# A change to a kernel

A Trainium2 kernel in raw Bass. Each change is traced through the code before it is run; then its result is given, and at the end why.

## The inputs

From the reference program:

~~~python
kernel_name = 'mk_prb_d1_jaxref_r8_848171'
_drawn_inputs = setup_inputs
def setup_inputs(seed: int=0):
    np.random.seed(seed)
    _w = jnp.asarray
    def _L0_attn_setup():
        import jax, jax.numpy as jnp
        import numpy as np
        HIDDEN = 512
        HEAD_DIM = 128
        N_Q_HEADS = 32
        N_KV_HEADS = 8
        SLIDING_WINDOW = 128
        ROPE_THETA = 10000.0
        BATCH, SEQ = (1, 256)
        def _rope(t, pos):
            d = t.shape[-1]
            half = d // 2
            inv_freq = ROPE_THETA ** (-jnp.arange(half, dtype=jnp.float32) / half)
            ang = pos[:, None].astype(jnp.float32) * inv_freq[None, :]
            cos = jnp.cos(ang)[None, :, None, :]
            sin = jnp.sin(ang)[None, :, None, :]
            t1, t2 = (t[..., :half], t[..., half:])
            return jnp.concatenate([t1 * cos - t2 * sin, t1 * sin + t2 * cos], axis=-1)
        key = jax.random.key(seed)
        ks = jax.random.split(key, 5)
        w_scale = HIDDEN ** (-0.5)
        return {'x': jax.random.normal(ks[0], (BATCH, SEQ, HIDDEN), jnp.float32), 'wq': jax.random.normal(ks[1], (HIDDEN, N_Q_HEADS * HEAD_DIM), jnp.float32) * w_scale, 'wk': jax.random.normal(ks[2], (HIDDEN, N_KV_HEADS * HEAD_DIM), jnp.float32) * w_scale, 'wv': jax.random.normal(ks[3], (HIDDEN, N_KV_HEADS * HEAD_DIM), jnp.float32) * w_scale, 'wo': jax.random.normal(ks[4], (N_Q_HEADS * HEAD_DIM, HIDDEN), jnp.float32) * w_scale}
    _L0_attn_in = _L0_attn_setup()
    def _L0_ffn_setup():
        import jax, jax.numpy as jnp
        import numpy as np
        H, FF = (512, 1792)
        B, S = (4, 256)
        key = jax.random.key(seed)
        ks = jax.random.split(key, 7)
        x = jax.random.normal(ks[0], (B, S, H), dtype=jnp.float32)
        gate_t = jax.random.randint(ks[1], (FF, H), -1, 2, dtype=jnp.int32)
        up_t = jax.random.randint(ks[2], (FF, H), -1, 2, dtype=jnp.int32)
        down_t = jax.random.randint(ks[3], (H, FF), -1, 2, dtype=jnp.int32)
        gate_s = jax.random.uniform(ks[4], (FF,), jnp.float32, 0.01, 0.1)
        up_s = jax.random.uniform(ks[5], (FF,), jnp.float32, 0.01, 0.1)
        down_s = jax.random.uniform(ks[6], (H,), jnp.float32, 0.01, 0.1)
        return {'x': x, 'gate_t': gate_t, 'up_t': up_t, 'down_t': down_t, 'gate_s': gate_s, 'up_s': up_s, 'down_s': down_s}
    _L0_ffn_in = _L0_ffn_setup()
    _d = {'L0_attn_x': _L0_attn_in['x'], 'L0_attn_wq': _L0_attn_in['wq'], 'L0_attn_wk': _L0_attn_in['wk'], 'L0_attn_wv': _L0_attn_in['wv'], 'L0_attn_wo': _L0_attn_in['wo'], 'L0_ffn_gate_t': _L0_ffn_in['gate_t'], 'L0_ffn_up_t': _L0_ffn_in['up_t'], 'L0_ffn_down_t': _L0_ffn_in['down_t'], 'L0_ffn_gate_s': _L0_ffn_in['gate_s'], 'L0_ffn_up_s': _L0_ffn_in['up_s'], 'L0_ffn_down_s': _L0_ffn_in['down_s']}
    _x0 = _d['L0_attn_x']
    _d['L0_attn_x'] = jax.random.normal(jax.random.fold_in(jax.random.key(seed), 1), (8, 256, 512), dtype=_x0.dtype)
    del _x0
    return _d
def setup_inputs(seed=0):
    import zlib
    import numpy as np
    out = dict(_drawn_inputs(seed))
    spreads = {}
    factors = {}
    for name, (base, spread) in spreads.items():
        noise = np.random.default_rng([zlib.crc32(name.encode()), seed]).standard_normal(out[name].shape)
        drawn = base * np.exp(spread * noise) if base else spread * noise
        out[name] = jnp.asarray(drawn.astype(out[name].dtype))
    for name, factor in factors.items():
        out[name] = (out[name] * factor).astype(out[name].dtype)
    return out
~~~

## The kernel

This version passes the check below. Parts that the changes do not touch are left out, as marked.

~~~python
from contextlib import ExitStack
import concourse.bass as bass
import numpy as np
from concourse import mybir
F32 = mybir.dt.float32
F32R = mybir.dt.float32r
I32 = mybir.dt.int32
ACT = mybir.ActivationFunctionType
ALU = mybir.AluOpType
P = 128
BATCH, SEQ, HID = 8, 256, 512
TOKENS = BATCH * SEQ
FF = 1792
Q_HEADS, KV_HEADS, DH = 32, 8, 128
HALF = DH // 2
WINDOW = 128
THETA = 10000.0
EPS = 1e-5
SM_SCALE = DH ** -0.5
MASKED = -3.0e38
BIGGEST = 3.4e38
KB = HID // P
CHUNK = 512
CHUNKS = TOKENS // CHUNK
TB = CHUNK // P
G = Q_HEADS // KV_HEADS
FBLOCKS = FF // P
PAIRS = FBLOCKS // 2
TILES = TOKENS // P
K_TILE, Q_TILE, V_TILE, O_TILE = 0, 1, 1 + G, 2 + G
IN_TILES, W_TILES = 2 + G, 2 + 2 * G
RAW = 5
F_TILES = 6
# ... lines 34 to 43 left out
def block_kernel(nc, x, wq, wk, wv, wo, gate, up, down, gate_s, up_s, down_s, rope, masks, ident, out):
    with ExitStack() as ctx:
        def sem(name):
            return ctx.enter_context(nc.semaphore(name))
        def tensors(stack, **shapes):
            return [stack.enter_context(nc.sbuf_tensor(n, s, d)) for n, (s, d) in shapes.items()]
        xt_hi, xt_lo, acc, rope_sb, mask_sb, ident_sb, gs_sb, us_sb, ds_sb = tensors(
            ctx, xt_hi=([P, KB, TOKENS], F32R), xt_lo=([P, KB, TOKENS], F32R),
            acc=([P, TILES, HID], F32), rope_sb=([P, 2, SEQ], F32), mask_sb=([P, 3 * P], F32),
            ident_sb=([P, P], F32), gs_sb=([P, FBLOCKS], F32), us_sb=([P, FBLOCKS], F32),
            ds_sb=([P, HID], F32))
        with ExitStack() as ff:
            (fw_hi, fw_lo, h_hi, h_lo, fraw, gated, h32, scaled, xn, stats, moments, var_eps, rstd) = tensors(
                ff, fw_hi=([P, F_TILES, 512], F32R), fw_lo=([P, F_TILES, 512], F32R),
                h_hi=([P, 2, TOKENS], F32R), h_lo=([P, 2, TOKENS], F32R),
                fraw=([P, F_TILES, 512], I32), gated=([P, 2, CHUNK], F32), h32=([P, 2, CHUNK], F32),
                scaled=([P, 2, HID], F32), xn=([P, TB, HID], F32), stats=([P, TILES, 6], F32),
                moments=([P, TILES, 2], F32), var_eps=([P, 2, TILES], F32), rstd=([P, TILES], F32))
        (aw_hi, aw_lo, q_sb, k_sb, swap, vt_sb, v_hi, v_lo, s_late, s_early, pt_hi, pt_lo, at_hi, at_lo,
         negmax, sums, rsums, araw) = tensors(
            ctx, aw_hi=([P, W_TILES, 512], F32R), aw_lo=([P, W_TILES, 512], F32R),
# ... lines 65 to 69 left out
            negmax=([P, 2, 2 * G], F32), sums=([P, 2, 2 * G], F32), rsums=([P, 2, 2 * G], F32),
            araw=([P, RAW, 512], F32))
        bank = [ctx.enter_context(nc.psum_tensor(f"bank{i}", [P, 512], F32)) for i in range(8)]
        x_loaded = [sem(f"x_loaded{c}") for c in range(CHUNKS)]
        ident_loaded, scales_loaded, tables_loaded = sem("ident_loaded"), sem("scales_loaded"), sem("tables_loaded")
        stats_done, moments_done, eps_added = sem("stats_done"), sem("moments_done"), sem("eps_added")
        sqrt_done, rstd_done, xn_done = sem("sqrt_done"), sem("rstd_done"), sem("xn_done")
        xt_ready, xt_hi_done, xt_lo_done = sem("xt_ready"), sem("xt_hi_done"), sem("xt_lo_done")
        fraw_loaded = [sem(f"fraw_loaded{i}") for i in range(F_TILES)]
        fw_hi_done, fw_lo_done = sem("fw_hi_done"), sem("fw_lo_done")
        gate_ready, up_ready, silu_done, h32_done = sem("gate_ready"), sem("up_ready"), sem("silu_done"), sem("h32_done")
        h_hi_done, h_lo_done = sem("h_hi_done"), sem("h_lo_done")
        down_ready, down_scaled, ff_added = sem("down_ready"), sem("down_scaled"), sem("ff_added")
        araw_loaded = [sem(f"araw_loaded{i}") for i in range(RAW)]
# ... lines 84 to 92 left out
        def in_pass(r, per_pass, item, before=0):
            return r * per_pass + (item + 1 + before)
        def in_step(g, c, per_step, item, before=0):
            return g * (CHUNKS * per_step) + (c * per_step + item + 1 + before)
        def held(engine, count):
            return count if isinstance(count, int) else engine.to_reg(count)
        def tokens(c):
            return slice(c * CHUNK, (c + 1) * CHUNK)
        def f32(ap):
            return ap.bitcast(F32)
        def weight_block(w, tile, kb):
            return w[:, tile, kb * P:(kb + 1) * P]
        GU = 2 * CHUNKS
        PT_BANK = (5, 6)
        AT_BANK = 7
        block = ctx.enter_context(nc.Block())
        @block.sync
        def _(sp):
            x_v = x.rearrange("(c t p) h -> c p t h", c=CHUNKS, p=P)
            out_v = out.rearrange("(c t p) h -> c p t h", c=CHUNKS, p=P)
            sp.dma_start(acc[:, 0:TB, :], x_v[0]).then_inc(x_loaded[0], 16)
            sp.dma_start(ident_sb[:], ident).then_inc(ident_loaded, 16)
            for c in range(1, CHUNKS):
                sp.dma_start(acc[:, c * TB:(c + 1) * TB, :], x_v[c]).then_inc(x_loaded[c], 16)
            def load_ff(r, tile):
                src = (gate, up, gate, up, down, down)[tile]
                f = r * 2 + (0, 0, 1, 1, 0, 1)[tile]
                sp.dma_start(fraw[:, tile, :], src[f]).then_inc(fraw_loaded[tile], 16)
            for tile in range(F_TILES):
                load_ff(0, tile)
            for dst, src in ((gs_sb, gate_s), (us_sb, up_s)):
                sp.dma_start(dst[:], src).then_inc(scales_loaded, 16)
            sp.dma_start(ds_sb[:], down_s.partition_broadcast(P)).then_inc(scales_loaded, 16)
            sp.dma_start(rope_sb[:].rearrange("p a s -> p (a s)"), rope).then_inc(tables_loaded, 16)
            sp.dma_start(mask_sb[:], masks).then_inc(tables_loaded, 16)
            with sp.Fori(0, PAIRS - 1) as r:
                for tile in range(F_TILES):
                    sp.wait_ge(fw_lo_done, in_pass(r, F_TILES, tile))
                    load_ff(r + 1, tile)
            def load_attention(g, tile):
                slot = tile % RAW
                if tile == K_TILE:
                    src = wk[g]
                elif tile < V_TILE:
                    src = wq[g * G + (tile - Q_TILE)]
                elif tile == V_TILE:
                    src = wv[g]
                else:
                    src = wo[g * G + (tile - O_TILE)]
                sp.dma_start(araw[:, slot, :], src).then_inc(araw_loaded[slot], 16)
            for tile in range(RAW):
                load_attention(0, tile)
            for tile in range(RAW, W_TILES):
                sp.wait_ge(aw_lo_done, tile - RAW + 1)
                load_attention(0, tile)
            with sp.Fori(0, KV_HEADS - 1) as g:
                for tile in range(W_TILES):
                    sp.wait_ge(aw_lo_done, g * W_TILES + (W_TILES + tile - RAW + 1))
                    load_attention(g + 1, tile)
            for c in range(CHUNKS):
                sp.wait_ge(wo_added, in_step(KV_HEADS - 1, c, TB, TB - 1, TB))
                sp.dma_start(out_v[c], acc[:, c * TB:(c + 1) * TB, :]).then_inc(stored, 16)
            sp.wait_ge(stored, 16 * CHUNKS)
        @block.tensor
        def _(pe):
            def product(dst, w_hi, w_lo, x_hi, x_lo, first, last):
                nc.tensor.matmul(dst, w_hi, x_hi, start=first, stop=False)
                nc.tensor.matmul(dst, w_hi, x_lo, start=False, stop=False)
                return nc.tensor.matmul(dst, w_lo, x_hi, start=False, stop=last)
            pe.wait_ge(ident_loaded, 16)
            for c in range(CHUNKS):
                pe.wait_ge(xn_done, TB * (c + 1))
                for kb in range(KB):
                    n = c * KB + kb
                    if n >= 8:
                        pe.wait_ge(xt_lo_done, n - 7)
                    for t in range(TB):
                        last = nc.tensor.transpose(bank[n % 8][:, t * P:(t + 1) * P],
                                                   xn[:, t, kb * P:(kb + 1) * P], ident_sb[:])
                    last.then_inc(xt_ready, 1)
            pe.wait_ge(xt_lo_done, CHUNKS * KB)
            def gate_up(r, f, c):
                n = f * CHUNKS + c
                for which, (ready, free) in enumerate(((gate_ready, silu_done), (up_ready, h32_done))):
                    if c == 0:
                        pe.wait_ge(fw_lo_done, in_pass(r, F_TILES, 2 * f + which))
                    pe.wait_ge(free, in_pass(r, GU, n - 2, GU))
                    dst = bank[2 * which + n % 2][:]
                    for kb in range(KB):
                        last = product(dst, weight_block(fw_hi, 2 * f + which, kb),
                                       weight_block(fw_lo, 2 * f + which, kb),
                                       xt_hi[:, kb, tokens(c)], xt_lo[:, kb, tokens(c)],
                                       kb == 0, kb == KB - 1)
                    last.then_inc(ready, 1)
            def down_tile(r, m):
                c = m // TB
                if m == 0:
                    pe.wait_ge(fw_lo_done, in_pass(r, F_TILES, F_TILES - 1))
                if m % TB == 0:
                    pe.wait_ge(h_lo_done, in_pass(r, GU, CHUNKS + c, GU))
                pe.wait_ge(down_scaled, in_pass(r, TILES, m - 4, TILES))
                dst = bank[4 + m % 4][:]
                rows = slice(m * P, (m + 1) * P)
                for f in range(2):
                    last = product(dst, h_hi[:, f, rows], h_lo[:, f, rows], fw_hi[:, 4 + f, :],
                                   fw_lo[:, 4 + f, :], f == 0, f == 1)
                last.then_inc(down_ready, 1)
            with pe.Fori(0, PAIRS) as r:
                for f in range(2):
                    for c in range(CHUNKS):
                        gate_up(r, f, c)
                for m in range(TILES):
                    down_tile(r, m)
            pe.wait_ge(down_scaled, TILES * (PAIRS + 1))
            def project(g, c, j):
                if c == 0:
                    pe.wait_ge(aw_lo_done, g * W_TILES + (j + 1))
                if j >= 2:
                    pe.wait_ge(cos_done, in_step(g, c, 1 + G, j - 2))
                for kb in range(KB):
                    last = product(bank[j % 2][:], weight_block(aw_hi, j, kb), weight_block(aw_lo, j, kb),
                                   xt_hi[:, kb, tokens(c)], xt_lo[:, kb, tokens(c)], kb == 0, kb == KB - 1)
                last.then_inc(proj_ready, 1)
            def project_next(g, c, j):
                if j < 2:
# ... lines 218 to 282 left out
            def step(g, c, has_next):
                scores(g, c, 0)
                if has_next:
                    project_next(g, c, K_TILE)
                scores(g, c, 1)
                if has_next:
                    for h in range(G - 1):
                        project_next(g, c, Q_TILE + h)
                transpose_probs(g, c, 0, 0)
                transpose_probs(g, c, 0, 1)
                if has_next:
                    project_next(g, c, Q_TILE + G - 1)
                transpose_probs(g, c, 0, 2)
                attend(g, c, 0, 0)
                if has_next:
                    project_next(g, c, V_TILE)
                transpose_probs(g, c, 1, 0)
                attend(g, c, 0, 1)
                transpose_probs(g, c, 1, 1)
                transpose_probs(g, c, 1, 2)
                output(g, c, 0, 0, has_next)
                attend(g, c, 1, 0)
                output(g, c, 0, 1, has_next)
                attend(g, c, 1, 1)
                output(g, c, 1, 0, has_next)
                if has_next:
                    pe.wait_ge(vt_done, in_step(g, c + 1, 1, 0))
                    pe.wait_ge(at_done, in_step(g, c, 4, 3))
                    transpose_v()
                output(g, c, 1, 1, has_next)
# ... lines 313 to 320 left out
                step(KV_HEADS - 1, c, c < CHUNKS - 1)
        @block.scalar
        def _(act):
            for c in range(CHUNKS):
                cols = slice(c * TB, (c + 1) * TB)
                act.wait_ge(eps_added, c + 1)
                nc.scalar.activation(var_eps[:, 1, cols], var_eps[:, 0, cols], ACT.Sqrt).then_inc(sqrt_done, 1)
            for n in range(CHUNKS * KB):
                act.wait_ge(xt_ready, n + 1)
                nc.scalar.activation(xt_hi[:, n % KB, tokens(n // KB)], bank[n % 8][:],
                                     ACT.Copy).then_inc(xt_hi_done, 1)
            def split_ff(r, tile):
                act.wait_ge(fraw_loaded[tile], r * 16 + 16)
                nc.scalar.activation(fw_hi[:, tile, :], fraw[:, tile, :], ACT.Copy).then_inc(fw_hi_done, 1)
            def h_high(r, n):
                act.wait_ge(h32_done, in_pass(r, GU, n, GU))
                nc.scalar.activation(h_hi[:, n // CHUNKS, tokens(n % CHUNKS)], h32[:, n % 2, :],
                                     ACT.Copy).then_inc(h_hi_done, 1)
            def ff_pass(r, has_next):
                for n in range(GU):
                    slot_read = held(act, in_pass(r, GU, n - 2, GU))
                    ready = held(act, in_pass(r, GU, n))
                    act.wait_ge(scales_loaded, 48)
                    act.wait_ge(gate_ready, ready)
                    act.wait_ge(h32_done, slot_read)
                    f = n // CHUNKS
                    nc.scalar.activation(gated[:, n % 2, :], bank[n % 2][:], ACT.Silu,
                                         scale=gs_sb[:, bass.ds(r * 2 + f, 1)]).then_inc(silu_done, 1)
                    if n > 0:
                        h_high(r, n - 1)
                    if n == 0:
                        for tile in (4, 5):
                            split_ff(r, tile)
                    if n == CHUNKS and has_next:
                        act.wait_ge(up_ready, in_pass(r, GU, n - 1))
                        for tile in (0, 1):
                            split_ff(r + 1, tile)
                h_high(r, GU - 1)
                if has_next:
                    act.wait_ge(up_ready, in_pass(r, GU, GU - 1))
                    for tile in (2, 3):
                        split_ff(r + 1, tile)
            for tile in range(4):
                split_ff(0, tile)
            with act.Fori(0, PAIRS - 1) as r:
                ff_pass(r, True)
            ff_pass(PAIRS - 1, False)
            def swap_halves(g, c, j):
                n = (1 + G) * c + j
                act.wait_ge(proj_ready, in_step(g, c, IN_TILES, j))
                if not (isinstance(g, int) and g == 0 and n < 2):
                    act.wait_ge(qk_done, in_step(g, c, 1 + G, j - 2))
                nc.scalar.activation(swap[0:HALF, n % 2, :], bank[j % 2][HALF:P, :], ACT.Copy)
                nc.scalar.activation(swap[HALF:P, n % 2, :], bank[j % 2][0:HALF, :],
                                     ACT.Copy).then_inc(swapped, 1)
            def copy_vt(g, c):
                act.wait_ge(proj_ready, in_step(g, c, IN_TILES, V_TILE))
                nc.scalar.activation(vt_sb[:], bank[V_TILE % 2][:], ACT.Copy).then_inc(vt_done, 1)
# ... lines 379 to 403 left out
            def step(g, c, has_next):
                ng, nxt = (g, c + 1) if c + 1 < CHUNKS else (g + 1, 0)
                for which in range(3):
                    exponentials(g, c, 0, which)
                if has_next:
                    swap_halves(ng, nxt, K_TILE)
                exponentials(g, c, 1, 0)
                exponentials(g, c, 1, 1)
                if has_next:
                    swap_halves(ng, nxt, Q_TILE)
                exponentials(g, c, 1, 2)
                if has_next:
                    swap_halves(ng, nxt, Q_TILE + 1)
                    swap_halves(ng, nxt, Q_TILE + 2)
                pt_high(g, c, 0, 0)
                pt_high(g, c, 0, 1)
                if has_next:
                    swap_halves(ng, nxt, Q_TILE + 3)
                pt_high(g, c, 0, 2)
                at_high(g, c, 0, 0)
                if has_next:
                    copy_vt(ng, nxt)
                pt_high(g, c, 1, 0)
                at_high(g, c, 0, 1)
                pt_high(g, c, 1, 1)
                pt_high(g, c, 1, 2)
                at_high(g, c, 1, 0)
                at_high(g, c, 1, 1)
                if has_next:
                    v_high(ng, nxt)
# ... lines 434 to 443 left out
        def _(dve):
            for s, n in ((silu_done, GU), (h32_done, GU), (h_lo_done, GU), (down_scaled, TILES),
                         (ff_added, TILES), (scores_used, 6), (pt_done, 6), (wo_added, TB)):
                dve.sem_inc(s, n)
            def statistics(c):
                dve.wait_ge(x_loaded[c], 16)
                for t in range(c * TB, (c + 1) * TB):
                    last = nc.vector.bn_stats(stats[:, t, :], acc[:, t, :])
                last.then_inc(stats_done, 1)
                dve.wait_ge(stats_done, c + 1)
                for t in range(c * TB, (c + 1) * TB):
                    last = nc.vector.bn_aggr(moments[:, t, :], stats[:, t, :])
                last.then_inc(moments_done, 1)
                dve.wait_ge(moments_done, c + 1)
                cols = slice(c * TB, (c + 1) * TB)
                nc.vector.tensor_scalar(var_eps[:, 0, cols], moments[:, cols, 1], EPS, None,
                                        ALU.add).then_inc(eps_added, 1)
            def normalise(c):
                cols = slice(c * TB, (c + 1) * TB)
                dve.wait_ge(sqrt_done, c + 1)
                nc.vector.reciprocal(rstd[:, cols], var_eps[:, 1, cols]).then_inc(rstd_done, 1)
                dve.wait_ge(rstd_done, c + 1)
                if c > 0:
                    dve.wait_ge(xt_ready, KB * c)
                for t in range(TB):
                    tile = c * TB + t
                    nc.vector.tensor_scalar(xn[:, t, :], acc[:, tile, :], moments[:, tile, 0:1],
                                            rstd[:, tile:tile + 1], ALU.subtract,
                                            ALU.mult).then_inc(xn_done, 1)
            def xt_low(n):
                dve.wait_ge(xt_hi_done, n + 1)
                dst = (slice(None), n % KB, tokens(n // KB))
                nc.vector.tensor_tensor(xt_lo[dst], bank[n % 8][:], f32(xt_hi[dst]),
                                        ALU.subtract).then_inc(xt_lo_done, 1)
            for c in range(CHUNKS):
                statistics(c)
            for c in range(CHUNKS):
                normalise(c)
                for kb in range(KB):
                    xt_low(c * KB + kb)
            def hidden(r, n):
                dve.wait_ge(silu_done, in_pass(r, GU, n, GU))
                dve.wait_ge(up_ready, in_pass(r, GU, n))
                dve.wait_ge(h_lo_done, in_pass(r, GU, n - 2, GU))
                f = n // CHUNKS
                nc.vector.scalar_tensor_tensor(h32[:, n % 2, :], bank[2 + n % 2][:],
                                               us_sb[:, bass.ds(r * 2 + f, 1)], gated[:, n % 2, :],
                                               ALU.mult, ALU.mult).then_inc(h32_done, 1)
            dve.wait_ge(scales_loaded, 48)
            def split_ff(r, tile):
                dve.wait_ge(fw_hi_done, in_pass(r, F_TILES, tile))
                nc.vector.tensor_tensor(fw_lo[:, tile, :], fraw[:, tile, :], f32(fw_hi[:, tile, :]),
                                        ALU.subtract).then_inc(fw_lo_done, 1)
            def ff_pass(r, has_next):
                for n in range(GU):
                    hidden(r, n)
                    if n == 0:
                        for tile in (4, 5):
                            split_ff(r, tile)
                    if n == CHUNKS + 1 and has_next:
                        for tile in (0, 1):
                            split_ff(r + 1, tile)
                for m in range(TILES):
                    if m == 2 and has_next:
                        for tile in (2, 3):
                            split_ff(r + 1, tile)
                    dve.wait_ge(down_ready, in_pass(r, TILES, m))
                    dve.wait_ge(ff_added, in_pass(r, TILES, m - 2, TILES))
                    nc.vector.tensor_tensor(scaled[:, m % 2, :], bank[4 + m % 4][:], ds_sb[:],
                                            ALU.mult).then_inc(down_scaled, 1)
            for tile in range(4):
                split_ff(0, tile)
            with dve.Fori(0, PAIRS - 1) as r:
                ff_pass(r, True)
            ff_pass(PAIRS - 1, False)
            def split_attention(g, tile):
                slot = tile % RAW
                dve.wait_ge(araw_loaded[slot], g * (16 * (W_TILES // RAW)) + (tile // RAW + 1) * 16)
                nc.vector.tensor_copy(aw_hi[:, tile, :], araw[:, slot, :]).then_inc(aw_hi_done, 1)
            def rotated(dst_g, c, j):
                return k_sb[:, c % 2, :] if j == K_TILE else q_sb[:, j - Q_TILE, :]
            def halves(ap):
                return ap.rearrange("p (b s) -> p b s", s=SEQ)
# ... lines 527 to 633 left out
                step(KV_HEADS - 1, c, c < CHUNKS - 1)
        @block.gpsimd
        def _(pool):
            def ff_pass(r):
                for n in range(GU):
                    pool.wait_ge(h_hi_done, in_pass(r, GU, n))
                    cols = (slice(None), n // CHUNKS, tokens(n % CHUNKS))
                    nc.gpsimd.tensor_tensor(h_lo[cols], h32[:, n % 2, :], f32(h_hi[cols]),
                                            ALU.subtract).then_inc(h_lo_done, 1)
                for m in range(TILES):
                    pool.wait_ge(down_scaled, in_pass(r, TILES, m, TILES))
                    pool.wait_ge(ff_added, in_pass(r, TILES, m - TILES, TILES))
                    nc.gpsimd.tensor_tensor(acc[:, m, :], acc[:, m, :], scaled[:, m % 2, :],
                                            ALU.add).then_inc(ff_added, 1)
            pool.wait_ge(xn_done, TILES)
            with pool.Fori(0, PAIRS) as r:
                ff_pass(r)
            def split_attention(g, tile):
                pool.wait_ge(aw_hi_done, g * W_TILES + (tile + 1))
                nc.gpsimd.tensor_tensor(aw_lo[:, tile, :], araw[:, tile % RAW, :], f32(aw_hi[:, tile, :]),
                                        ALU.subtract).then_inc(aw_lo_done, 1)
            def times_sin(g, c, j):
                n = (1 + G) * c + j
                pool.wait_ge(swapped, in_step(g, c, 1 + G, j))
                s = swap[:, n % 2, :].rearrange("p (b s) -> p b s", s=SEQ)
                sin = rope_sb[:, 1:2, :].broadcast_to([P, CHUNK // SEQ, SEQ])
                nc.gpsimd.tensor_tensor(s, s, sin, ALU.mult).then_inc(sin_done, 1)
            def normalise(g, c, b):
                pool.wait_ge(rsums_done, in_step(g, c, 2, b))
                for s, cols in ((s_early, slice(G, 2 * G)), (s_late, slice(0, G))):
                    keys = s.shape[-1]
                    r = rsums[:, b, cols].unsqueeze(2).broadcast_to([P, G, keys])
                    nc.gpsimd.tensor_tensor(s[:, b, :, :], s[:, b, :, :], r, ALU.mult).then_inc(probs_done, 1)
            def step(g, c, has_next):
                ng, nxt = (g, c + 1) if c + 1 < CHUNKS else (g + 1, 0)
                if c == 0:
                    for tile in range(O_TILE, W_TILES):
                        split_attention(g, tile)
                if has_next:
                    times_sin(ng, nxt, K_TILE)
                normalise(g, c, 0)
                if has_next:
                    times_sin(ng, nxt, Q_TILE)
                    times_sin(ng, nxt, Q_TILE + 1)
                normalise(g, c, 1)
                if has_next:
                    times_sin(ng, nxt, Q_TILE + 2)
                    times_sin(ng, nxt, Q_TILE + 3)
                if c == CHUNKS - 2 and has_next and not (isinstance(g, int) and g == KV_HEADS - 1):
                    for tile in range(IN_TILES):
                        split_attention(g + 1, tile)
            pool.wait_ge(tables_loaded, 32)
            for tile in range(IN_TILES):
                split_attention(0, tile)
            for j in range(1 + G):
                times_sin(0, 0, j)
            with pool.Fori(0, KV_HEADS - 1) as g:
                for c in range(CHUNKS):
                    step(g, c, True)
            for c in range(CHUNKS):
                step(KV_HEADS - 1, c, c < CHUNKS - 1)
def kernel(L0_attn_x, L0_attn_wq, L0_attn_wk, L0_attn_wv, L0_attn_wo, L0_ffn_gate_t, L0_ffn_up_t,
# ... lines 696 to 698 left out
    def columns(w, blocks):
        w = np.asarray(w).reshape(KB, P, blocks, P)
        return np.ascontiguousarray(w.transpose(2, 1, 0, 3)).reshape(blocks, P, KB * P)
    def rows(w):
        return np.ascontiguousarray(w).reshape(-1, P, HID)
# ... lines 704 to 720 left out
    aps = [nc.dram_tensor(n, a.shape, mybir.dt.from_np(a.dtype), kind="ExternalInput").ap()
           for n, a in data.items()]
    out = nc.dram_tensor("out", (TOKENS, HID), F32, kind="ExternalOutput").ap()
# ... lines 724 to 727 left out
~~~

## The check

Each version is built for the chip and then run in the instruction-level simulator with its race detector on. The run must end, and the outputs must be finite and agree with the reference within bounds. A version can fail by a data race, a semaphore race, a deadlock, NaN or inf, wrong values, a read of memory that it has not written, or a refusal by the build. The simulator fills memory that was never written with NaN and refuses most reads of bytes that still belong to an earlier tile.

## Change 1, to the kernel above

~~~diff
--- before.py
+++ after.py
@@ -7,6 +7,7 @@
 I32 = mybir.dt.int32
 ACT = mybir.ActivationFunctionType
 ALU = mybir.AluOpType
+AX = mybir.AxisListType
 P = 128
 BATCH, SEQ, HID = 8, 256, 512
 TOKENS = BATCH * SEQ
@@ -53,12 +54,13 @@
             ident_sb=([P, P], F32), gs_sb=([P, FBLOCKS], F32), us_sb=([P, FBLOCKS], F32),
             ds_sb=([P, HID], F32))
         with ExitStack() as ff:
-            (fw_hi, fw_lo, h_hi, h_lo, fraw, gated, h32, scaled, xn, stats, moments, var_eps, rstd) = tensors(
+            (fw_hi, fw_lo, h_hi, h_lo, fraw, gated, h32, scaled, xn, stats, moments, var_eps, power, rstd, peaks, flags) = tensors(
                 ff, fw_hi=([P, F_TILES, 512], F32R), fw_lo=([P, F_TILES, 512], F32R),
                 h_hi=([P, 2, TOKENS], F32R), h_lo=([P, 2, TOKENS], F32R),
                 fraw=([P, F_TILES, 512], I32), gated=([P, 2, CHUNK], F32), h32=([P, 2, CHUNK], F32),
-                scaled=([P, 2, HID], F32), xn=([P, TB, HID], F32), stats=([P, TILES, 6], F32),
-                moments=([P, TILES, 2], F32), var_eps=([P, 2, TILES], F32), rstd=([P, TILES], F32))
+                scaled=([P, 2, HID], F32), xn=([P, 2, TB, HID], F32), stats=([P, TILES, 6], F32),
+                moments=([P, TILES, 2], F32), var_eps=([P, TILES], F32), power=([P, TB], F32),
+                rstd=([P, TILES], F32), peaks=([P, 2], F32), flags=([P, 2], F32))
         (aw_hi, aw_lo, q_sb, k_sb, swap, vt_sb, v_hi, v_lo, s_late, s_early, pt_hi, pt_lo, at_hi, at_lo,
          negmax, sums, rsums, araw) = tensors(
             ctx, aw_hi=([P, W_TILES, 512], F32R), aw_lo=([P, W_TILES, 512], F32R),
@@ -70,13 +72,14 @@
             negmax=([P, 2, 2 * G], F32), sums=([P, 2, 2 * G], F32), rsums=([P, 2, 2 * G], F32),
             araw=([P, RAW, 512], F32))
         bank = [ctx.enter_context(nc.psum_tensor(f"bank{i}", [P, 512], F32)) for i in range(8)]
-        x_loaded = [sem(f"x_loaded{c}") for c in range(CHUNKS)]
+        x_loaded = [[sem(f"x_loaded{c}_{t}") for t in range(TB)] for c in range(CHUNKS)]
         ident_loaded, scales_loaded, tables_loaded = sem("ident_loaded"), sem("scales_loaded"), sem("tables_loaded")
         stats_done, moments_done, eps_added = sem("stats_done"), sem("moments_done"), sem("eps_added")
-        sqrt_done, rstd_done, xn_done = sem("sqrt_done"), sem("rstd_done"), sem("xn_done")
+        power_set, rstd_done, xn_done = sem("power_set"), sem("rstd_done"), sem("xn_done")
         xt_ready, xt_hi_done, xt_lo_done = sem("xt_ready"), sem("xt_hi_done"), sem("xt_lo_done")
         fraw_loaded = [sem(f"fraw_loaded{i}") for i in range(F_TILES)]
         fw_hi_done, fw_lo_done = sem("fw_hi_done"), sem("fw_lo_done")
+        peak_done, flag_done = sem("peak_done"), sem("flag_done")
         gate_ready, up_ready, silu_done, h32_done = sem("gate_ready"), sem("up_ready"), sem("silu_done"), sem("h32_done")
         h_hi_done, h_lo_done = sem("h_hi_done"), sem("h_lo_done")
         down_ready, down_scaled, ff_added = sem("down_ready"), sem("down_scaled"), sem("ff_added")
@@ -103,6 +106,7 @@
         def weight_block(w, tile, kb):
             return w[:, tile, kb * P:(kb + 1) * P]
         GU = 2 * CHUNKS
+        GATE_UP, DOWN = 0, 1
         PT_BANK = (5, 6)
         AT_BANK = 7
         block = ctx.enter_context(nc.Block())
@@ -110,16 +114,22 @@
         def _(sp):
             x_v = x.rearrange("(c t p) h -> c p t h", c=CHUNKS, p=P)
             out_v = out.rearrange("(c t p) h -> c p t h", c=CHUNKS, p=P)
-            sp.dma_start(acc[:, 0:TB, :], x_v[0]).then_inc(x_loaded[0], 16)
-            sp.dma_start(ident_sb[:], ident).then_inc(ident_loaded, 16)
-            for c in range(1, CHUNKS):
-                sp.dma_start(acc[:, c * TB:(c + 1) * TB, :], x_v[c]).then_inc(x_loaded[c], 16)
+            def load_x(c):
+                for t in range(TB):
+                    sp.dma_start(acc[:, c * TB + t, :], x_v[c][:, t, :]).then_inc(x_loaded[c][t], 16)
             def load_ff(r, tile):
                 src = (gate, up, gate, up, down, down)[tile]
                 f = r * 2 + (0, 0, 1, 1, 0, 1)[tile]
                 sp.dma_start(fraw[:, tile, :], src[f]).then_inc(fraw_loaded[tile], 16)
-            for tile in range(F_TILES):
+            load_x(0)
+            sp.dma_start(ident_sb[:], ident).then_inc(ident_loaded, 16)
+            for tile in (0, 1):
                 load_ff(0, tile)
+            load_x(1)
+            for tile in range(2, F_TILES):
+                load_ff(0, tile)
+            for c in range(2, CHUNKS):
+                load_x(c)
             for dst, src in ((gs_sb, gate_s), (us_sb, up_s)):
                 sp.dma_start(dst[:], src).then_inc(scales_loaded, 16)
             sp.dma_start(ds_sb[:], down_s.partition_broadcast(P)).then_inc(scales_loaded, 16)
@@ -155,54 +165,73 @@
             sp.wait_ge(stored, 16 * CHUNKS)
         @block.tensor
         def _(pe):
-            def product(dst, w_hi, w_lo, x_hi, x_lo, first, last):
-                nc.tensor.matmul(dst, w_hi, x_hi, start=first, stop=False)
-                nc.tensor.matmul(dst, w_hi, x_lo, start=False, stop=False)
-                return nc.tensor.matmul(dst, w_lo, x_hi, start=False, stop=last)
-            pe.wait_ge(ident_loaded, 16)
-            for c in range(CHUNKS):
+            def product(dst, w_hi, w_lo, x_hi, x_lo, first, last, w_lo_too=True, x_lo_too=True):
+                passes = [(w_hi, x_hi)] + [(w_hi, x_lo)] * x_lo_too + [(w_lo, x_hi)] * w_lo_too
+                for n, (w, v) in enumerate(passes):
+                    mm = nc.tensor.matmul(dst, w, v, start=first and n == 0,
+                                          stop=last and n == len(passes) - 1)
+                return mm
+            def transpose_rows(c):
                 pe.wait_ge(xn_done, TB * (c + 1))
                 for kb in range(KB):
                     n = c * KB + kb
-                    if n >= 8:
-                        pe.wait_ge(xt_lo_done, n - 7)
+                    if c > 0:
+                        pe.wait_ge(xt_lo_done, n - KB + 1)
                     for t in range(TB):
-                        last = nc.tensor.transpose(bank[n % 8][:, t * P:(t + 1) * P],
-                                                   xn[:, t, kb * P:(kb + 1) * P], ident_sb[:])
+                        last = nc.tensor.transpose(bank[4 + kb][:, t * P:(t + 1) * P],
+                                                   xn[:, c % 2, t, kb * P:(kb + 1) * P], ident_sb[:])
                     last.then_inc(xt_ready, 1)
-            pe.wait_ge(xt_lo_done, CHUNKS * KB)
-            def gate_up(r, f, c):
+            def gate_or_up(r, f, c, which, with_lo):
                 n = f * CHUNKS + c
-                for which, (ready, free) in enumerate(((gate_ready, silu_done), (up_ready, h32_done))):
-                    if c == 0:
-                        pe.wait_ge(fw_lo_done, in_pass(r, F_TILES, 2 * f + which))
-                    pe.wait_ge(free, in_pass(r, GU, n - 2, GU))
-                    dst = bank[2 * which + n % 2][:]
-                    for kb in range(KB):
-                        last = product(dst, weight_block(fw_hi, 2 * f + which, kb),
-                                       weight_block(fw_lo, 2 * f + which, kb),
-                                       xt_hi[:, kb, tokens(c)], xt_lo[:, kb, tokens(c)],
-                                       kb == 0, kb == KB - 1)
-                    last.then_inc(ready, 1)
-            def down_tile(r, m):
-                c = m // TB
-                if m == 0:
-                    pe.wait_ge(fw_lo_done, in_pass(r, F_TILES, F_TILES - 1))
-                if m % TB == 0:
-                    pe.wait_ge(h_lo_done, in_pass(r, GU, CHUNKS + c, GU))
-                pe.wait_ge(down_scaled, in_pass(r, TILES, m - 4, TILES))
-                dst = bank[4 + m % 4][:]
-                rows = slice(m * P, (m + 1) * P)
-                for f in range(2):
-                    last = product(dst, h_hi[:, f, rows], h_lo[:, f, rows], fw_hi[:, 4 + f, :],
-                                   fw_lo[:, 4 + f, :], f == 0, f == 1)
-                last.then_inc(down_ready, 1)
-            with pe.Fori(0, PAIRS) as r:
-                for f in range(2):
+                ready, free = ((gate_ready, silu_done), (up_ready, h32_done))[which]
+                if c == 0:
+                    pe.wait_ge(fw_lo_done, in_pass(r, F_TILES, 2 * f + which))
+                pe.wait_ge(free, in_pass(r, GU, n - 2, GU))
+                for kb in range(KB):
+                    last = product(bank[2 * which + n % 2][:], weight_block(fw_hi, 2 * f + which, kb),
+                                   weight_block(fw_lo, 2 * f + which, kb), xt_hi[:, kb, tokens(c)],
+                                   xt_lo[:, kb, tokens(c)], kb == 0, kb == KB - 1, w_lo_too=with_lo)
+                last.then_inc(ready, 1)
+            def gates_and_ups(r, blocks, with_lo):
+                for f in blocks:
                     for c in range(CHUNKS):
-                        gate_up(r, f, c)
+                        for which in range(2):
+                            gate_or_up(r, f, c, which, with_lo)
+            def downs(r, with_lo):
                 for m in range(TILES):
-                    down_tile(r, m)
+                    c = m // TB
+                    if m % TB == 0:
+                        pe.wait_ge(h_lo_done, in_pass(r, GU, CHUNKS + c, GU))
+                    pe.wait_ge(down_scaled, in_pass(r, TILES, m - 4, TILES))
+                    rows = slice(m * P, (m + 1) * P)
+                    for f in range(2):
+                        last = product(bank[4 + m % 4][:], h_hi[:, f, rows], h_lo[:, f, rows],
+                                       fw_hi[:, 4 + f, :], fw_lo[:, 4 + f, :], f == 0, f == 1,
+                                       x_lo_too=with_lo)
+                    last.then_inc(down_ready, 1)
+            def by_flag(r, which, work):
+                known = held(pe, in_pass(r, 2, 0 if which == GATE_UP else 1))
+                pe.wait_ge(flag_done, 1)
+                pe.wait_ge(flag_done, known)
+                biggest_lo = pe.value_load(flags[0:1, which:which + 1].bitcast(I32))
+                with pe.If_ne(pe.to_reg(biggest_lo), 0):
+                    work(True)
+                with pe.Else():
+                    work(False)
+            def ff_pass(r, blocks):
+                by_flag(r, GATE_UP, lambda with_lo: gates_and_ups(r, blocks, with_lo))
+                by_flag(r, DOWN, lambda with_lo: downs(r, with_lo))
+            pe.wait_ge(ident_loaded, 16)
+            transpose_rows(0)
+            for c in range(CHUNKS):
+                pe.wait_ge(xt_lo_done, KB * (c + 1))
+                gate_or_up(0, 0, c, 0, True)
+                if c + 1 < CHUNKS:
+                    transpose_rows(c + 1)
+                gate_or_up(0, 0, c, 1, True)
+            ff_pass(0, (1,))
+            with pe.Fori(1, PAIRS) as r:
+                ff_pass(r, (0, 1))
             pe.wait_ge(down_scaled, TILES * (PAIRS + 1))
             def project(g, c, j):
                 if c == 0:
@@ -321,14 +350,11 @@
                 step(KV_HEADS - 1, c, c < CHUNKS - 1)
         @block.scalar
         def _(act):
-            for c in range(CHUNKS):
-                cols = slice(c * TB, (c + 1) * TB)
-                act.wait_ge(eps_added, c + 1)
-                nc.scalar.activation(var_eps[:, 1, cols], var_eps[:, 0, cols], ACT.Sqrt).then_inc(sqrt_done, 1)
-            for n in range(CHUNKS * KB):
-                act.wait_ge(xt_ready, n + 1)
-                nc.scalar.activation(xt_hi[:, n % KB, tokens(n // KB)], bank[n % 8][:],
-                                     ACT.Copy).then_inc(xt_hi_done, 1)
+            def xt_high(c):
+                for kb in range(KB):
+                    act.wait_ge(xt_ready, c * KB + kb + 1)
+                    nc.scalar.activation(xt_hi[:, kb, tokens(c)], bank[4 + kb][:],
+                                         ACT.Copy).then_inc(xt_hi_done, 1)
             def split_ff(r, tile):
                 act.wait_ge(fraw_loaded[tile], r * 16 + 16)
                 nc.scalar.activation(fw_hi[:, tile, :], fraw[:, tile, :], ACT.Copy).then_inc(fw_hi_done, 1)
@@ -336,7 +362,7 @@
                 act.wait_ge(h32_done, in_pass(r, GU, n, GU))
                 nc.scalar.activation(h_hi[:, n // CHUNKS, tokens(n % CHUNKS)], h32[:, n % 2, :],
                                      ACT.Copy).then_inc(h_hi_done, 1)
-            def ff_pass(r, has_next):
+            def ff_pass(r, has_next, with_rows=False):
                 for n in range(GU):
                     slot_read = held(act, in_pass(r, GU, n - 2, GU))
                     ready = held(act, in_pass(r, GU, n))
@@ -346,6 +372,8 @@
                     f = n // CHUNKS
                     nc.scalar.activation(gated[:, n % 2, :], bank[n % 2][:], ACT.Silu,
                                          scale=gs_sb[:, bass.ds(r * 2 + f, 1)]).then_inc(silu_done, 1)
+                    if with_rows and n + 1 < CHUNKS:
+                        xt_high(n + 1)
                     if n > 0:
                         h_high(r, n - 1)
                     if n == 0:
@@ -360,9 +388,13 @@
                     act.wait_ge(up_ready, in_pass(r, GU, GU - 1))
                     for tile in (2, 3):
                         split_ff(r + 1, tile)
-            for tile in range(4):
+            for tile in (0, 1):
                 split_ff(0, tile)
-            with act.Fori(0, PAIRS - 1) as r:
+            xt_high(0)
+            for tile in (2, 3):
+                split_ff(0, tile)
+            ff_pass(0, True, with_rows=True)
+            with act.Fori(1, PAIRS - 1) as r:
                 ff_pass(r, True)
             ff_pass(PAIRS - 1, False)
             def swap_halves(g, c, j):
@@ -446,9 +478,9 @@
                          (ff_added, TILES), (scores_used, 6), (pt_done, 6), (wo_added, TB)):
                 dve.sem_inc(s, n)
             def statistics(c):
-                dve.wait_ge(x_loaded[c], 16)
-                for t in range(c * TB, (c + 1) * TB):
-                    last = nc.vector.bn_stats(stats[:, t, :], acc[:, t, :])
+                for t in range(TB):
+                    dve.wait_ge(x_loaded[c][t], 16)
+                    last = nc.vector.bn_stats(stats[:, c * TB + t, :], acc[:, c * TB + t, :])
                 last.then_inc(stats_done, 1)
                 dve.wait_ge(stats_done, c + 1)
                 for t in range(c * TB, (c + 1) * TB):
@@ -456,31 +488,23 @@
                 last.then_inc(moments_done, 1)
                 dve.wait_ge(moments_done, c + 1)
                 cols = slice(c * TB, (c + 1) * TB)
-                nc.vector.tensor_scalar(var_eps[:, 0, cols], moments[:, cols, 1], EPS, None,
+                nc.vector.tensor_scalar(var_eps[:, cols], moments[:, cols, 1], EPS, None,
                                         ALU.add).then_inc(eps_added, 1)
             def normalise(c):
-                cols = slice(c * TB, (c + 1) * TB)
-                dve.wait_ge(sqrt_done, c + 1)
-                nc.vector.reciprocal(rstd[:, cols], var_eps[:, 1, cols]).then_inc(rstd_done, 1)
                 dve.wait_ge(rstd_done, c + 1)
-                if c > 0:
-                    dve.wait_ge(xt_ready, KB * c)
+                if c >= 2:
+                    dve.wait_ge(xt_ready, KB * (c - 1))
                 for t in range(TB):
                     tile = c * TB + t
-                    nc.vector.tensor_scalar(xn[:, t, :], acc[:, tile, :], moments[:, tile, 0:1],
+                    nc.vector.tensor_scalar(xn[:, c % 2, t, :], acc[:, tile, :], moments[:, tile, 0:1],
                                             rstd[:, tile:tile + 1], ALU.subtract,
                                             ALU.mult).then_inc(xn_done, 1)
-            def xt_low(n):
-                dve.wait_ge(xt_hi_done, n + 1)
-                dst = (slice(None), n % KB, tokens(n // KB))
-                nc.vector.tensor_tensor(xt_lo[dst], bank[n % 8][:], f32(xt_hi[dst]),
-                                        ALU.subtract).then_inc(xt_lo_done, 1)
-            for c in range(CHUNKS):
-                statistics(c)
-            for c in range(CHUNKS):
-                normalise(c)
+            def xt_low(c):
                 for kb in range(KB):
-                    xt_low(c * KB + kb)
+                    dve.wait_ge(xt_hi_done, c * KB + kb + 1)
+                    nc.vector.tensor_tensor(xt_lo[:, kb, tokens(c)], bank[4 + kb][:],
+                                            f32(xt_hi[:, kb, tokens(c)]),
+                                            ALU.subtract).then_inc(xt_lo_done, 1)
             def hidden(r, n):
                 dve.wait_ge(silu_done, in_pass(r, GU, n, GU))
                 dve.wait_ge(up_ready, in_pass(r, GU, n))
@@ -489,17 +513,32 @@
                 nc.vector.scalar_tensor_tensor(h32[:, n % 2, :], bank[2 + n % 2][:],
                                                us_sb[:, bass.ds(r * 2 + f, 1)], gated[:, n % 2, :],
                                                ALU.mult, ALU.mult).then_inc(h32_done, 1)
-            dve.wait_ge(scales_loaded, 48)
             def split_ff(r, tile):
                 dve.wait_ge(fw_hi_done, in_pass(r, F_TILES, tile))
                 nc.vector.tensor_tensor(fw_lo[:, tile, :], fraw[:, tile, :], f32(fw_hi[:, tile, :]),
                                         ALU.subtract).then_inc(fw_lo_done, 1)
-            def ff_pass(r, has_next):
+            def find_peak(r, which):
+                tiles = slice(0, 4) if which == GATE_UP else slice(4, 6)
+                dve.wait_ge(fw_lo_done, in_pass(r, F_TILES, tiles.stop - 1))
+                nc.vector.tensor_reduce(peaks[:, which:which + 1], f32(fw_lo[:, tiles, :]), AX.XY,
+                                        ALU.max, apply_absolute_value=True).then_inc(peak_done, 1)
+            def ff_pass(r, has_next, with_rows=False):
                 for n in range(GU):
+                    if with_rows and n + 1 < CHUNKS:
+                        if n + 2 < CHUNKS:
+                            statistics(n + 2)
+                        xt_low(n + 1)
+                        if n + 2 < CHUNKS:
+                            normalise(n + 2)
+                    if with_rows and n == CHUNKS - 1:
+                        for tile in (2, 3):
+                            split_ff(0, tile)
+                        find_peak(0, GATE_UP)
                     hidden(r, n)
-                    if n == 0:
+                    if n == CHUNKS:
                         for tile in (4, 5):
                             split_ff(r, tile)
+                        find_peak(r, DOWN)
                     if n == CHUNKS + 1 and has_next:
                         for tile in (0, 1):
                             split_ff(r + 1, tile)
@@ -507,13 +546,21 @@
                     if m == 2 and has_next:
                         for tile in (2, 3):
                             split_ff(r + 1, tile)
+                        find_peak(r + 1, GATE_UP)
                     dve.wait_ge(down_ready, in_pass(r, TILES, m))
                     dve.wait_ge(ff_added, in_pass(r, TILES, m - 2, TILES))
                     nc.vector.tensor_tensor(scaled[:, m % 2, :], bank[4 + m % 4][:], ds_sb[:],
                                             ALU.mult).then_inc(down_scaled, 1)
-            for tile in range(4):
+            statistics(0)
+            for tile in (0, 1):
                 split_ff(0, tile)
-            with dve.Fori(0, PAIRS - 1) as r:
+            normalise(0)
+            statistics(1)
+            xt_low(0)
+            normalise(1)
+            dve.wait_ge(scales_loaded, 48)
+            ff_pass(0, True, with_rows=True)
+            with dve.Fori(1, PAIRS - 1) as r:
                 ff_pass(r, True)
             ff_pass(PAIRS - 1, False)
             def split_attention(g, tile):
@@ -634,20 +681,41 @@
                 step(KV_HEADS - 1, c, c < CHUNKS - 1)
         @block.gpsimd
         def _(pool):
-            def ff_pass(r):
+            nc.gpsimd.memset(power[:], -0.5).then_inc(power_set, 1)
+            pool.wait_ge(power_set, 1)
+            for c in range(CHUNKS):
+                cols = slice(c * TB, (c + 1) * TB)
+                pool.wait_ge(eps_added, c + 1)
+                nc.gpsimd.tensor_tensor(rstd[:, cols], var_eps[:, cols], power[:],
+                                        ALU.pow).then_inc(rstd_done, 1)
+            def spread_peak(which, count):
+                found = held(pool, count)
+                pool.wait_ge(peak_done, 1)
+                pool.wait_ge(peak_done, found)
+                nc.gpsimd.partition_all_reduce(flags[:, which:which + 1], peaks[:, which:which + 1], P,
+                                               bass.bass_isa.ReduceOp.max).then_inc(flag_done, 1)
+            def ff_pass(r, has_next, first=False):
                 for n in range(GU):
+                    if first and n == 2:
+                        spread_peak(GATE_UP, 1)
+                    if n == CHUNKS + 2:
+                        spread_peak(DOWN, in_pass(r, 2, 1))
                     pool.wait_ge(h_hi_done, in_pass(r, GU, n))
                     cols = (slice(None), n // CHUNKS, tokens(n % CHUNKS))
                     nc.gpsimd.tensor_tensor(h_lo[cols], h32[:, n % 2, :], f32(h_hi[cols]),
                                             ALU.subtract).then_inc(h_lo_done, 1)
                 for m in range(TILES):
+                    if m == 4 and has_next:
+                        spread_peak(GATE_UP, in_pass(r + 1, 2, 0))
                     pool.wait_ge(down_scaled, in_pass(r, TILES, m, TILES))
                     pool.wait_ge(ff_added, in_pass(r, TILES, m - TILES, TILES))
                     nc.gpsimd.tensor_tensor(acc[:, m, :], acc[:, m, :], scaled[:, m % 2, :],
                                             ALU.add).then_inc(ff_added, 1)
             pool.wait_ge(xn_done, TILES)
-            with pool.Fori(0, PAIRS) as r:
-                ff_pass(r)
+            ff_pass(0, True, first=True)
+            with pool.Fori(1, PAIRS - 1) as r:
+                ff_pass(r, True)
+            ff_pass(PAIRS - 1, False)
             def split_attention(g, tile):
                 pool.wait_ge(aw_hi_done, g * W_TILES + (tile + 1))
                 nc.gpsimd.tensor_tensor(aw_lo[:, tile, :], araw[:, tile % RAW, :], f32(aw_hi[:, tile, :]),
~~~

### Trace

**1. Hunks in order.**
- `AX` is added.
- The `ff` stack: `xn` gets two slots, `var_eps` halves, and `power`, `peaks`, `flags` are new.
- `x_loaded` becomes one semaphore per tile. `power_set`, `peak_done` and `flag_done` are new, and `sqrt_done` goes.
- SP: x and weight loads are interleaved.
- PE: `product` takes switches. Transposes use banks 4 to 7 and interleave with gate/up of pass 0. `by_flag` branches on `flags`, and the `fw_lo_done` wait in downs goes.
- ACT: the Sqrt goes, `xt_high` works per chunk, and pass 0 is peeled.
- DVE: `find_peak` is added, tiles 4 and 5 are split at `n == CHUNKS`, and pass 0 is peeled.
- Pool: `power`, `pow`, `spread_peak` and peeled passes.

**2. Constants.** CHUNKS=4, TB=4, KB=4, GU=8, TILES=16, PAIRS=7, F_TILES=6, W_TILES=10, RAW=5.

**3. Does the start deadlock?** DVE runs `statistics(0)`, splits tiles 0 and 1, then `normalise(0)`, which needs `rstd_done` 1. Pool gives that after `eps_added` 1. PE transposes chunk 0 at `xn_done` 4; ACT's `xt_high(0)` follows its splits 0 and 1; `xt_low(0)` brings `xt_lo_done` to 4. PE runs gate 0, then `transpose_rows(1)` at `xn_done` 8, supplied by `normalise(1)` before DVE's `ff_pass`. DVE n=0 runs `xt_low(1)`, which needs ACT's `xt_high(1)` after silu 0; that silu needs gate 0 and the loaded scales. `normalise(2)` needs `xt_ready` 4, and `hidden(0)` needs up 0, issued after the transposes. At n=1, `normalise(3)` brings `xn_done` to 16 and releases pool's pass. `hidden(2)` needs `h_lo_done` 9, which pool gives before `spread_peak(GATE_UP, 1)`. That spread waits for DVE n=3, whose `hidden(3)` needs `h_lo_done` 10, also given before it. No cycle.

**4. Do later counts agree?** Peaks are counted GATE_UP 2r+1 and DOWN 2r+2. Pool asks `in_pass(r, 2, 1)` = 2r+2 and `in_pass(r + 1, 2, 0)` = 2r+3; PE asks the same of `flag_done`. At r=6, `has_next` is False everywhere, and 14 of each are made. For a middle pass r=3, DVE's GATE_UP peak for r=4 comes at m=2, and pool spreads it at m=4, while DVE at m=4 needs from pool only `ff_added` for m=2. This closes.

**5. PSUM.** `transpose_rows(1)` writes bank 4 with n=4 and waits `xt_lo_done` 1, the last reader of bank 4. DVE reads a bank only after `xt_hi_done`. Downs reach bank 4 after PE's wait for `xt_lo_done` 16. Gates keep banks 0 and 1, ups 2 and 3, under the old free semaphores. `pe.wait_ge(free, in_pass(r, GU, n - 2, GU))` closes it.

**6. Is `xn` reused too soon?** Chunk 2 rewrites slot 0 after `xt_ready` 4, and chunk 3 slot 1 after 8. These are all reads of those slots.

**7. Downs lost `fw_lo_done`.** `find_peak(r, DOWN)` waits `in_pass(r, F_TILES, 5)`, its increment leads to pool's `flag_done`, and PE waits that. The chain covers `fw_hi` and `fw_lo` tiles 4 and 5.

**8. `peaks` and `flags` among themselves.** `peaks[:, 0]` for r+1 is written at DVE m=2 of pass r, after down results that PE issued beyond its wait on the previous flag. `flags` is rewritten by pool only after that peak, hence after PE's load. Ordered.

**9. Numerics and operands.** The weights are -1, 0 or 1, so their low parts are zero and skipping them loses nothing. `power` is filled by `memset` behind `power_set`, and `var_eps` ** -0.5 is the reciprocal root. PE's `value_load`, pool's `pow` and `partition_all_reduce` rest on builder behaviour; the Trainium skill does not say.

**10. Whose bytes are the `ff` tensors?** `with ExitStack() as ff` closes before the attention tensors are allocated, so the latter begin where `ff` began. Bytes of the new `ff`, per partition: `fw_hi`, `fw_lo`, `fraw` 3·12288 = 36864; `h_hi`, `h_lo` 2·16384, making 69632; `gated`, `h32`, `scaled` 12288, making 81920; `xn` 16384, making 98304; `stats` 384, `moments` 128, `var_eps` 64, `power` 16, `rstd` 64, `peaks` 8, `flags` 8, making 98976. The old sum was 90112 + 704 = 90816. `peaks` and `flags` lie at about 98960 to 98976.

**11. Where is `araw`?** It is last in the attention list, 5·2048 = 10240 bytes. The shapes of `q_sb` to `at_lo` are left out, but the passing build bounds them. The Trainium skill's SBUF page gives about 208 KiB usable per partition, 212992 bytes. The permanent tensors take 3·32768 + 2048 + 1536 + 512 + 56 + 56 + 2048 = 104560. From the common base 108432 remain, so `araw` starts at or below 98192. It may start above the old end 90816, but not above the new end 98976. Some alignment padding does not change this: it only lowers the bound or shifts the tail up, and `araw` spans 10 KiB. So the new `ff` tail, unless `araw` lies wholly below it, falls inside `araw`; the case wholly below needs a start under 88736, where the old `xn` and `stats` would already have overlapped it, and then the new `xn` would too.

**12. What orders the load of `araw` after the last use of the tail?** SP's last loop trip is r=5, tile 5, waiting `fw_lo_done` 36. Then:
`for tile in range(RAW): load_attention(0, tile)`
has no wait. In the old kernel the small tail tensors and `xn` were finished in the prologue, before the passes. Now DVE's split (5, tile 5) gives 36, and after it come `find_peak(5, DOWN)`, `find_peak(6, GATE_UP)` and `find_peak(6, DOWN)`, writing `peaks`; pool reads those and writes `flags`; PE loads `flags`. None of these precedes SP's DMA through any semaphore, since SP waits on nothing they signal. The DMA into `araw` and these writes touch the same bytes unordered. The page on DMA engines makes the completion semaphore the ordering available, and DVE waits `araw_loaded` only after all passes.

**13. Could the slots miss the tail?** With `araw` between 90816 and 98192, the offset of `peaks` within it is 768 to 8144, always inside the first four slots, and all five are loaded without a wait. The overlap holds across that range.

**14. Weighing.** The counts, banks and early interleave hold. The fault met first is the enlarged `ff` area reaching `araw`: `peaks` and `flags`, live through the last pass, collide with DMAs gated only by `fw_lo_done` 36. This rests on the usable-size bound, as the middle shapes are left out. The forecast is a data race, with corrupted weights as its consequence if undetected.

Verdict before the run: it fails with a data race (chance of passing: 14 in 100).

### Result

The version failed with a data race.

~~~text
RaceCondition: Single-core race (core 0)
WRITE(araw) without proper synchronization with prior op WRITE(peaks) which is DVE instruction #241, but this WRITE is only synchronized with DVE instructions through #240. The current op is SDMA packets on HWDGE queue of SP (qSPDynamicHW) engines 0,1,2,3,4,5,6,7,8,9,10,11,12,13,14,15 (#65 on engine 0).
Prior Instruction I-4852 : DVE TensorReduce wait:S[fw_lo_done]>=R[DVE_tmp_4847] out=[dt.float32@peaks_set+1:[[2, 128], [1, 1]]] in=[dt.float32@fw_lo_set+2048:[[3072, 128], [512, 2], [1, 512]]] op=AluOpType.max axis=AxisListType.XY apply_absolute_value=True  update:S[peak_done]++1
Current Instruction I-128 :  SP DMACopy out=[dt.float32@araw_set+512:[[2560, 128], [1, 512]]] in=[dt.float32@wq_set:[[512, 128], [1, 512]]] queue=qSPDynamicHW mode=Copy oob_is_err=True cce_op=AluOpType.bypass single_packet=False ant_dge_precooked=True  update:S[araw_loaded1]+=16
~~~

## Trying a fix

Step 12 found this: DVE #241 is the TensorReduce of `find_peak` on `peaks`, one past #240, the DVE progress ordering the `wq` load. I-128 fills slot 1 (`araw_set+512`). `flags` shares the fault; both need bytes that outlive `ff`, keeping early loads.

~~~diff
--- before.py
+++ after.py
@@ -49,11 +49,11 @@
         def tensors(stack, **shapes):
             return [stack.enter_context(nc.sbuf_tensor(n, s, d)) for n, (s, d) in shapes.items()]
-        xt_hi, xt_lo, acc, rope_sb, mask_sb, ident_sb, gs_sb, us_sb, ds_sb = tensors(
+        xt_hi, xt_lo, acc, rope_sb, mask_sb, ident_sb, gs_sb, us_sb, ds_sb, peaks, flags = tensors(
             ctx, xt_hi=([P, KB, TOKENS], F32R), xt_lo=([P, KB, TOKENS], F32R),
             acc=([P, TILES, HID], F32), rope_sb=([P, 2, SEQ], F32), mask_sb=([P, 3 * P], F32),
             ident_sb=([P, P], F32), gs_sb=([P, FBLOCKS], F32), us_sb=([P, FBLOCKS], F32),
-            ds_sb=([P, HID], F32))
+            ds_sb=([P, HID], F32), peaks=([P, 2], F32), flags=([P, 2], F32))
         with ExitStack() as ff:
-            (fw_hi, fw_lo, h_hi, h_lo, fraw, gated, h32, scaled, xn, stats, moments, var_eps, power, rstd, peaks, flags) = tensors(
+            (fw_hi, fw_lo, h_hi, h_lo, fraw, gated, h32, scaled, xn, stats, moments, var_eps, power, rstd) = tensors(
                 ff, fw_hi=([P, F_TILES, 512], F32R), fw_lo=([P, F_TILES, 512], F32R),
                 h_hi=([P, 2, TOKENS], F32R), h_lo=([P, 2, TOKENS], F32R),
@@ -61,5 +61,5 @@
                 scaled=([P, 2, HID], F32), xn=([P, 2, TB, HID], F32), stats=([P, TILES, 6], F32),
                 moments=([P, TILES, 2], F32), var_eps=([P, TILES], F32), power=([P, TB], F32),
-                rstd=([P, TILES], F32), peaks=([P, 2], F32), flags=([P, 2], F32))
+                rstd=([P, TILES], F32))
         (aw_hi, aw_lo, q_sb, k_sb, swap, vt_sb, v_hi, v_lo, s_late, s_early, pt_hi, pt_lo, at_hi, at_lo,
          negmax, sums, rsums, araw) = tensors(
~~~

`peaks` and `flags` then share no bytes with `araw`. The remaining `ff` tail is finished in the prologue: DVE has waited on `rstd_done` and, through `xt_hi_done`, on the reads of `xn`. Permanent space grows by 16 bytes before padding; slot 1 meeting `peaks` near 98960 puts the end of `araw` below about 107200 of 108416, so it fits. The risk left is a fault in the last pass that this race hid. Chance of passing: 88 in 100.

The patched version passed the check.

The run confirms the repair in the simulator; the patched version was not run on a chip. It cures the fault by giving `peaks` and `flags` bytes of their own, and gives up no early load, only 16 bytes per partition before padding. The pass shows that the space suffices. The forecast's "finished in the prologue" is false: chunks 2 and 3 are normalised inside pass 0, still well before the loads of `araw`.

## Why change 1 failed

A tensor in a closed allocation scope may lose its bytes to a later one, so its last use must be ordered before the later tensor's first write. The message shows the shared bytes, and the Trainium skill's overview says that engines are ordered only by semaphores.

A chip would probably be harmed: pass 6 still writes `peaks`, likely over weights already loaded.

Before the change, `ff` ended at about 90816, below the start of `araw` that the message implies, and the use of its last tensors was over before the passes.

The trace in hindsight. The forecast of a data race was right, and step 12 decided it. Step 10's sums recount: 98976 against the old 90816.

Step 11 is false in one side case: a start under 88736 need not have met the old `stats`, since `araw` from 79872 or lower ends before byte 90112, where `stats` began. The forecast did not turn on it.

Steps 11 and 13 rested on left-out attention shapes; the lower limit 90816 was an assumption. The message settles this: `peaks_set+1`, byte 98964 by the shapes, in slot 1 puts the start of `araw` above 94868 and at most 96916. The run of the patched version settles the doubt in step 9 about the builder accepting `value_load`, `pow` and `partition_all_reduce`.

To carry over. When a change enlarges a closed allocation scope or makes a tensor in it live longer, sum the bytes, find which later tensors reuse them, and check that the first write of each is ordered after the last use of the bytes it takes.
